# A change to a kernel

A Trainium2 kernel in raw Bass. Each change is traced through the code before it is run; then its result is given, and at the end why.

## The inputs

From the reference program:

~~~python
kernel_name = 'mk_audio_tower_d1_tok_audfeat512_r4_ba0586'
~~~

The reference program's inputs, by name, type and shape:

~~~text
x: float32 [16, 8008, 1]
L0_tok_W: float32 [128, 64]
L0_tok_pos_embed: float32 [1, 250, 128]
L0_attn_A: float32 [2, 128, 16]
L0_attn_D_skip: float32 [2, 128]
L0_attn_WB: float32 [2, 128, 16]
L0_attn_bB: float32 [2, 16]
L0_attn_WC: float32 [2, 128, 16]
L0_attn_bC: float32 [2, 16]
L0_attn_Wdt: float32 [2, 128, 128]
L0_attn_bdt: float32 [2, 128]
L0_attn_Wlin: float32 [2, 128, 128]
L0_attn_blin: float32 [2, 128]
L0_attn_Wdec: float32 [128, 128]
L0_attn_bdec: float32 [128]
L0_ffn_Wr: float32 [128, 8]
L0_ffn_br: float32 [8]
L0_ffn_W1: float32 [8, 128, 512]
L0_ffn_b1: float32 [8, 512]
L0_ffn_W2: float32 [8, 512, 128]
L0_ffn_b2: float32 [8, 128]
~~~

## The kernel

This version passes the check below. Parts that the changes do not touch are left out, as marked.

~~~python
import numpy as np
import concourse.bass as bass
from concourse import mybir
from contextlib import ExitStack
SEQS, LENGTH, CHANNELS, STATES, LAYERS = 16, 249, 128, 16, 2
PATCH, STRIDE = 64, 32
EXPERTS, HIDDEN, TOP = 8, 512, 2
PER_TILE = 2
TOK = PER_TILE * LENGTH
TILES = SEQS // PER_TILE
TOKENS = SEQS * LENGTH
SLOTS = TILES * LAYERS
GROUPS = CHANNELS // (128 // STATES)
GCH = CHANNELS // GROUPS
BANK = 512
CHUNK = 125
CHUNKS = 4
# ... lines 18 to 21 left out
BLOCKS = (TOKENS * TOP) // 128 + EXPERTS
# ... lines 23 to 25 left out
ROW = CHANNELS + 1
# ... lines 27 to 29 left out
def audio_tower(nc, x_rows, w_tok, pos, a_cols, w_dt, w_b, w_c, w_lin, w_dec, vecs, w_r, b_r, w_up, w_down,
                spread, gather, eye, before, small, places, out):
    f32, f32r, bf16, i32 = mybir.dt.float32, mybir.dt.float32r, mybir.dt.bfloat16, mybir.dt.int32
    queue = nc.dram_tensor("queue", (QUEUE_ROWS, ROW), f32, kind="Internal").ap()
    results = nc.dram_tensor("results", (TOP * RESULT, CHANNELS), f32, kind="Internal").ap()
    ALU, ACT, AX = mybir.AluOpType, mybir.ActivationFunctionType, mybir.AxisListType
    with ExitStack() as ctx:
        def sb(name, shape, dt=f32):
            return ctx.enter_context(nc.sbuf_tensor(name, shape, dt))
        def sem(name):
            return ctx.enter_context(nc.semaphore(name))
# ... lines 41 to 61 left out
        brr = sb("brr", [128, EXPERTS])
# ... lines 63 to 69 left out
        first_of = sml[:, 0:8]
        region = sml[:, 8:16]
        valid = sml[0:CHUNK, 16:20]
# ... lines 73 to 75 left out
        plc = sb("plc", [CHUNK, TOP, CHUNKS])
# ... lines 77 to 104 left out
        prob = sb("prob", E3)
        small_k = sb("small_k", [CHUNK, CHUNKS])
        top = sb("top", [CHUNK, TOP, CHUNKS])
        key = sb("key", [CHUNK, CHUNKS])
        same = sb("same", E3)
        hot = [sb(f"hot{j}", E3) for j in range(TOP)]
        left = sb("left", E3)
        taken = sb("taken", E3, bf16)
        fill = sb("fill", [128, EXPERTS])
        seat = sb("seat", E3)
        pick = sb("pick", E3)
        seat_f = sb("seat_f", [CHUNK, TOP, CHUNKS])
        seats = sb("seats", [CHUNK, TOP, CHUNKS], i32)
        staged = sb("staged", [CHUNK, TOP, CHUNKS, ROW])
        gates = sb("gates", [CHUNK, TILES, TOP, CHUNKS])
# ... lines 120 to 130 left out
        def lay(store, at, n, parts=128):
# ... lines 132 to 138 left out
        psum = ctx.enter_context(nc.psum_tensor("psum", [128, 8 * BANK], f32))
        def bank(k, n=TOK, p=128):
            return psum[0:p, k * BANK:k * BANK + n]
# ... lines 142 to 144 left out
        DT, DX, NSUM, POST, PRE = 0, 2, 5, 6, 7
        param_in, tok_in, moe_in = sem("param_in"), sem("tok_in"), sem("moe_in")
        consts = sem("consts")
        rep_dt, rep_dx = sem("rep_dt"), sem("rep_dx")
        exp_done, b_done, scan_done = sem("exp_done"), sem("b_done"), sem("scan_done")
        hc_done, nsum_done = sem("hc_done"), sem("nsum_done")
        diag_done, abs_done, zexp_done, zlog_done = (sem(n) for n in ("diag_done", "abs_done", "zexp_done", "zlog_done"))
        relu_done, lin_done, linb_done = sem("relu_done"), sem("lin_done"), sem("linb_done")
        dec_done, resid_done = sem("dec_done"), sem("resid_done")
        tok_done, h_done, cenm_done, cen_done = sem("tok_done"), sem("h_done"), sem("cenm_done"), sem("cen_done")
        sq_done, var_done, ln_done, rstd_done, y0_done = (sem(n) for n in ("sq_done", "var_done", "ln_done", "rstd_done", "y0_done"))
        wdt_done, z_done, dt_done, dx_done = (sem(n) for n in ("wdt_done", "z_done", "dt_done", "dx_done"))
        hi_done, dtlo_done, dxlo_done, s_in = sem("hi_done"), sem("dtlo_done"), sem("dxlo_done"), sem("s_in")
        wb_done, b_ready, wc_done, c_ready = (sem(n) for n in ("wb_done", "b_ready", "wc_done", "c_ready"))
        (r_cenm, r_cen, r_sq, r_var, r_ln, r_rstd, r_xn, r_logit, r_shift, r_pexp, r_step, r_mask, r_prefix, r_seats,
# ... lines 160 to 165 stand in the diff
        xg_in = [sem(f"xg_in{b}") for b in range(4)]
        goes_set = sem("goes_set")
        turned, xT_ready, goes_ready, up_copied, down_copied = (sem(n) for n in ("turned", "xT_ready", "goes_ready", "up_copied", "down_copied"))
        up_done, relu_a, relu_v, down_done, y_ready = (sem(n) for n in ("up_done", "relu_a", "relu_v", "down_done", "y_ready"))
        stored = [sem(f"stored{b}") for b in range(2)]
        yb_in = [sem(f"yb_in{b}") for b in range(4)]
        half_sum, summed = sem("half_sum"), sem("summed")
        out_done = sem("out_done")
        block = ctx.enter_context(nc.Block())
# ... lines 175 to 184 stand in the diff
            pair(2, True, False, True)
            with engine.Fori(3, TILES - 1) as t:
                pair(t, True, True, True)
# ... lines 188 to 196 stand in the diff
            return (i % 4) * 4 + i // 4
        def scatter_half(h, layer):
            return 1 - parity_of(h, layer)
        def tile_of(tensor, t):
# ... lines 201 to 213 stand in the diff
                          tok=0, h=1, cenm=2, cen=3, sq=4, var=5, lnv=6, rstd=7, normal=8)
            return at
        PARAM_DMAS = 19
        CONSTS = 2 + 4 + 1 + 2 * LAYERS + LAYERS + 5
        @block.sync
        def _(sp):
            for dst, src in ((wtok[:], w_tok), (wdt[:], w_dt), (wb16[:], w_b), (wc16[:], w_c), (vec[:], vecs),
                             (acol[:], a_cols), (pos2[:, 0, :], pos), (pos2[:, 1, :], pos), (spread_in[:], spread),
                             (gath[:], gather), (wlin[:], w_lin), (wdec[:], w_dec), (ident[:], eye), (before_in[:], before),
                             (wr[:], w_r), (brr[:], b_r), (sml[:], small), (plc[:, 0, :], places[:, 0, :]), (plc[:, 1, :], places[:, 1, :])):
# ... lines 224 to 229 left out
            for k in range(TOK, CHUNKS * CHUNK):
                none = results.rearrange("(a r) d -> a r d", r=CHUNKS * CHUNK)[:, k, :]
                sp.dma_start(none, padding[0:TOP * TILES, 0:CHANNELS]).then_inc(spare_in, 16)
            def place_split(x, par):
                first_hi, second_hi, lo_x = ((2 * x + 1, 2 * x + 2, x + 1) if isinstance(x, int) else
                                             (sp.snap(2 * x + 1), sp.snap(2 * x + 2), sp.snap(x + 1)))
                for n, (S, hi, lo, lo_done) in enumerate(((S_dt, dt_hi, dt_lo, dtlo_done), (S_dx, dx_hi, dx_lo, dxlo_done))):
                    sp.wait_ge(hi_done, (first_hi, second_hi)[n])
                    sp.dma_start(S[par][0:64, 0, :].bitcast(f32), hi[0:64, :].bitcast(f32)).then_inc(s_in, 16)
                    sp.dma_start(S[par][64:128, 1, :].bitcast(f32), hi[64:128, :].bitcast(f32)).then_inc(s_in, 16)
                    sp.wait_ge(lo_done, lo_x)
# ... lines 241 to 247 stand in the diff
            sp.wait_ge(pad_set, 3)
            for e in range(EXPERTS):
                end = sp.value_load(ends[0:1, e:e + 1], min_val=0, max_val=SPARE - 128)
                sp.dma_start(queue[bass.ds(end, 128), :], padding[:]).then_inc(padded, 16)
            sp.wait_ge(scattered, 16 * TILES * CHUNKS * TOP)
            sp.wait_ge(padded, 16 * EXPERTS)
            sp.wait_ge(spare_in, 16 * (BLOCKS - FEWEST + CHUNKS * CHUNK - TOK))
            sp.wait_ge(t_ready, 1)
            def load(m, b, free):
                if isinstance(m, int):
                    row = sp.value_load(table[0:1, 0, m:m + 1], min_val=0, max_val=QUEUE_ROWS - 128)
                else:
                    row = sp.value_load(table[0:1, 0, bass.ds(m, 1)], min_val=0, max_val=QUEUE_ROWS - 128)
                if free is not None:
                    sp.wait_ge(turned, free)
                    sp.wait_ge(goes_ready, free)
                sp.dma_start(xg[b][:], queue[bass.ds(row, 128), :]).then_inc(xg_in[b], 16)
# ... lines 265 to 282 left out
        def _(pool):
            pool.dma_start(rows[0:STRIDE, :, :], x_rows[:, :, 0:LENGTH]).then_inc(tok_in, 16)
            pool.dma_start(rows[STRIDE:PATCH, :, :], x_rows[:, :, 1:LENGTH + 1]).then_inc(tok_in, 16)
            def low_dt(x):
                pool.wait_ge(hi_done, 2 * x + 1)
                if not early(x, 1):
                    pool.wait_ge(s_in, 128 * x)
                nc.gpsimd.tensor_tensor(dt_lo[:], dt[:], dt_hi[:].bitcast(f32), ALU.subtract).then_inc(dtlo_done, 1)
            low_dt(0)
            def scatter(t, j, k):
                if j == 0 and k == 0:
                    pool.wait_ge(r_seats, t + 1)
                    pool.wait_ge(r_staged, 2 * t + 2)
                    pool.wait_ge(r_places, t + 1)
                    if not isinstance(t, int):
                        nc.gpsimd.tensor_tensor(held[:], ident[0:1, 0:1], ident[0:1, 0:1], ALU.mult)
# ... lines 299 to 306 stand in the diff
                    pool.wait_ge(scan_done, 16 * h + i + 1)
                    if not (early(h, 1) and i < 8):
                        pool.wait_ge(nsum_done, 4 * h + i // 4 - 1)
                    nc.gpsimd.tensor_tensor(hc[i % 8][:], state[i % 4][:], C[par][:], ALU.mult).then_inc(hc_done, 1)
                    if project and i == at["dt_lo"]:
                        low_dt(project[0])
                    if route[2] is not None and i in at["scatters"]:
                        scatter(route[2], scatter_half(h, layer), at["scatters"].index(i))
            run_slots(pool, slot)
            for k in range(CHUNKS):
                scatter(TILES - 3, 1, k)
            for t in (TILES - 2, TILES - 1):
                for j in range(TOP):
                    for k in range(CHUNKS):
                        scatter(t, j, k)
            def store_rows(b, m, n, before_):
# ... lines 323 to 325 left out
                nc.gpsimd.tensor_copy(goes_now[b][:], goes[:, bass.ds(m, 1)]).then_inc(goes_set, 1)
# ... lines 327 to 340 left out
        def _(act):
            nc.scalar.preload_act_table_set("natural_log_exp_and_others")
            act.wait_ge(param_in, 16 * PARAM_DMAS)
            def z_rows(x, layer):
# ... lines 345 to 347 left out
                nc.scalar.activation(zpre[:], bank(PRE), ACT.Identity, bias=bdt(layer)).then_inc(z_done, 1)
# ... lines 349 to 357 left out
            def b_rows(x, par, layer):
# ... lines 359 to 361 left out
                nc.scalar.activation(B[par][:], bank(PRE), ACT.Identity, bias=bbr(layer)).then_inc(b_ready, 1)
            def c_rows(x, par, layer):
# ... lines 364 to 366 left out
                nc.scalar.activation(C[par][:], bank(PRE), ACT.Identity, bias=bcr(layer)).then_inc(c_ready, 1)
# ... lines 368 to 381 left out
            def centred(t):
# ... lines 383 to 385 left out
                nc.scalar.copy(cen[:], bank(PRE)).then_inc(cen_done, 1)
# ... lines 387 to 389 left out
            def log_variance(t):
                act.wait_ge(var_done, t + 1)
                nc.scalar.activation(rstd[:], bank(PRE), ACT.Ln, bias=epsc).then_inc(ln_done, 1)
# ... lines 393 to 395 left out
            def relu(h):
                act.wait_ge(nsum_done, 4 * h + 4)
                nc.scalar.activation(act_y[:], bank(NSUM), ACT.Relu).then_inc(relu_done, 1)
            def lin_bias(h, layer):
                act.wait_ge(lin_done, h + 1)
                nc.scalar.activation((Y[1], lin1)[layer][:], bank(POST), ACT.Identity, bias=bln(layer)).then_inc(linb_done, 1)
            def residual(t):
                act.wait_ge(dec_done, t + 1)
                if not early(t, 1):
                    act.wait_ge(r_trh, t)
                nc.scalar.activation(h_s[:, 0:TOK], bank(POST), ACT.Identity, bias=bdec).then_inc(resid_done, 1)
            def route_centred(t, k=POST):
                act.wait_ge(r_cenm, t + 1)
                if not early(t, 1):
                    act.wait_ge(r_xn, t)
                nc.scalar.copy(rcen[:], bank(k)).then_inc(r_cen, 1)
# ... lines 412 to 414 left out
            def route_log(t, k=POST):
                act.wait_ge(r_var, t + 1)
                nc.scalar.activation(rrstd[:], bank(k), ACT.Ln, bias=epsc).then_inc(r_ln, 1)
            def route_rstd(t):
                act.wait_ge(r_ln, t + 1)
                nc.scalar.activation(rrstd[:], rrstd[:], ACT.Exp, scale=-0.5).then_inc(r_rstd, 1)
            def route_exp(t):
                act.wait_ge(r_shift, t + 1)
                nc.scalar.activation(prob[:], prob[:], ACT.Exp).then_inc(r_pexp, 1)
            def route_htok(t):
                act.wait_ge(r_trh, t + 1)
                nc.scalar.copy(htok[:, bass.ds(t, 1), :].rearrange("p t n -> p (t n)"), bank(PRE, 512, CHUNK)).then_inc(r_htok, 1)
            def route_staged(t):
                act.wait_ge(r_trx, t + 1)
                if not early(t, 1):
                    act.wait_ge(scattered, 128 * t)
                for j in range(TOP):
                    nc.scalar.copy(staged[:, j, :, 0:CHANNELS],
                                   bank(PRE, 512, CHUNK).rearrange("p (k d) -> p k d", k=CHUNKS)).then_inc(r_staged, 1)
# ... lines 434 to 439 left out
                z_log(x)
                high_dt(x)
                high_dx(x)
            h_rows(0)
            centred(0)
            squared(0)
# ... lines 446 to 453 stand in the diff
                    if not (early(h, 1) and i < 4):
                        act.wait_ge(scan_done, 16 * h + i - 3)
                    nc.scalar.activation(decay[i % 4][:, :, 1:LENGTH],
                                         bank(DT + i % 2).rearrange("p (b t) -> p b t", b=PER_TILE)[:, :, 1:LENGTH],
                                         ACT.Exp, scale=acol[:, layer, group(i):group(i) + 1]).then_inc(exp_done, 1)
                    if after:
                        t, l = after
# ... lines 461 to 466 left out
                    if route[0] is not None:
# ... lines 468 to 530 left out
            def relus(b, n):
                act.wait_ge(up_done, n)
                for f in (0, 1):
                    ins = nc.scalar.activation(hid[b][:, f, :], up_out(b, f), ACT.Relu,
                                               bias=up_w[b][:, HIDDEN + f:HIDDEN + f + 1])
                ins.then_inc(relu_a, 1)
            def copy_up(m, b):
# ... lines 538 to 542 left out
                nc.scalar.copy(up_w[b][:], up_all[:, bass.ds(e, 1), :].rearrange("p e n -> p (e n)")).then_inc(up_copied, 1)
# ... lines 544 to 560 left out
            with act.Fori(0, TILES) as t:
# ... lines 562 to 564 left out
                act.dma_start(tile[:, 0:3 * CHUNK, :].rearrange("a (k p) d -> p (a k) d", k=3),
                              yb[:, bass.ds(t, 1), 0, 0:3, :].rearrange("p t k d -> p (t k) d")).then_inc(out_done, 16)
                act.dma_start(tile[:, 3 * CHUNK:TOK, :].rearrange("a p d -> p (a d)"),
                              yb[0:CHUNK_TOK[3], bass.ds(t, 1), 0, 3, :].rearrange("p t d -> p (t d)")).then_inc(out_done, 16)
            act.wait_ge(out_done, 16 * 2 * TILES)
        @block.vector
        def _(dve):
            nc.vector.memset(mean_w[:], 1.0 / CHANNELS).then_inc(consts, 1)
            for k in range(4):
                nc.vector.memset(decay[k][:, :, 0:1], 0.0).then_inc(consts, 1)
            nc.vector.memset(padding[:, 0:CHANNELS], 0.0).then_inc(pad_set, 1)
            nc.vector.memset(padding[:, CHANNELS:ROW].bitcast(i32), NOWHERE).then_inc(pad_set, 1)
            nc.vector.memset(h_s[:, TOK:CHUNKS * CHUNK], 0.0).then_inc(consts, 1)
            nc.vector.memset(xn[:, TOK:CHUNKS * CHUNK], 0.0).then_inc(consts, 1)
# ... lines 579 to 581 left out
            nc.vector.tensor_copy(fill[:], region).then_inc(consts, 1)
            nc.vector.tensor_scalar(cen_w[:], ident[:], 1.0 / CHANNELS, None, ALU.subtract).then_inc(consts, 1)
            nc.vector.tensor_copy(spreadr[:], spread_in[:]).then_inc(consts, 1)
            for l in range(LAYERS):
                nc.vector.tensor_scalar(dskip[:, l, :], ident[:], dsk(l), None, ALU.mult).then_inc(consts, 1)
                for wide, narrow in ((wb, wb16), (wc, wc16)):
                    nc.vector.tensor_copy(wide[:, l, :, :],
                                          narrow[:, l, :].unsqueeze(2).to_broadcast([128, STATES, GCH])).then_inc(consts, 1)
            def normal(t, h):
                dve.wait_ge(rstd_done, t + 1)
                if h is not None:
                    dve.wait_ge(diag_done, h + 1)
                nc.vector.tensor_tensor(Y[0][:], cen[:], rstd[:], ALU.mult).then_inc(y0_done, 1)
            def step(x):
                dve.wait_ge(zlog_done, x + 1)
                if not early(x, 1):
                    dve.wait_ge(dtlo_done, x)
                nc.vector.scalar_tensor_tensor(out=dt[:], in0=zpre[:], scalar=0.0, in1=zexp[:], op0=ALU.max,
                                               op1=ALU.add).then_inc(dt_done, 1)
            def step_times_y(x, layer):
                dve.wait_ge(dt_done, x + 1)
                nc.vector.tensor_tensor(dx[:], dt[:], Y[layer][:], ALU.mult).then_inc(dx_done, 1)
            def low_dx(x):
                dve.wait_ge(hi_done, 2 * x + 2)
# ... lines 606 to 619 stand in the diff
                return a.unsqueeze(1).to_broadcast(E3)
            def route_norm(t):
                dve.wait_ge(r_rstd, t + 1)
# ... lines 623 to 698 stand in the diff
                        dve.wait_ge(hc_done, 16 * h + i - 3)
                    nc.vector.tensor_tensor_scan(state[i % 4][:], decay[i % 4][:].rearrange("p b t -> p (b t)"),
                                                 bank(DX + i % 3), 0.0, ALU.mult, ALU.add).then_inc(scan_done, 1)
                    if embed is not None and i == at["normal"]:
                        normal(embed, h)
                    if project:
                        x, l, _ = project
                        if i == at["dt"]:
                            step(x)
                        if i == at["dx"]:
                            step_times_y(x, l)
# ... lines 710 to 725 stand in the diff
                ins.then_inc(t_step, 1)
                dve.wait_ge(t_step, count[0])
            nblk, upto, start, here, tmp = (a[:] for a in tab8)
            nc.vector.tensor_copy(ends[:], fill[:]).then_inc(pad_set, 1)
            link(nc.vector.tensor_tensor(nblk, fill[:], region, ALU.subtract))
            link(nc.vector.tensor_scalar(blocks_i[:], nblk, 127.0, None, ALU.add))
            link(nc.vector.tensor_scalar(blocks_i[:], blocks_i[:], 7, None, ALU.logical_shift_right))
            link(nc.vector.tensor_copy(nblk, blocks_i[:]))
            link(nc.vector.memset(here, 1.0))
            link(nc.vector.tensor_tensor_scan(upto, here, nblk, 0.0, ALU.mult, ALU.add))
            link(nc.vector.tensor_tensor(start, upto, nblk, ALU.subtract))
            link(nc.vector.tensor_scalar(here, start, number, None, ALU.is_le))
            link(nc.vector.tensor_scalar(nblk, upto, number, None, ALU.is_gt))
            link(nc.vector.tensor_tensor(here, here, nblk, ALU.mult))
            link(nc.vector.tensor_scalar(tmp, start, number, -128.0, ALU.subtract, ALU.mult))
# ... lines 741 to 747 left out
            nc.vector.tensor_reduce(tab[:, 1:2], tmp, AX.X, ALU.add).then_inc(t_cols, 1)
            dve.wait_ge(t_rows, 1)
            nc.vector.tensor_copy(table[:].rearrange("a c m -> a (c m)"), bank(4, 2 * BLOCKS, 1)).then_inc(t_ready, 1)
            dve.wait_ge(moe_in, 32)
            dve.wait_ge(t_ready, 1)
            def copy_down(e, b):
                nc.vector.tensor_copy(down_w[b][:], down_all[:, bass.ds(e, 1), :].rearrange("p e n -> p (e n)")).then_inc(down_copied, 1)
            def copy_goes(m, q, nth):
                dve.wait_ge(xg_in[q], 16 * nth)
                nc.vector.tensor_copy(goes[:, bass.ds(m, 1)], xg[q][:, CHANNELS:ROW].bitcast(i32)).then_inc(goes_ready, 1)
            def relus(b, n):
                dve.wait_ge(up_done, n)
                for f in (2, 3):
                    ins = nc.vector.tensor_scalar(hid[b][:, f, :], up_out(b, f),
                                                  up_w[b][:, HIDDEN + f:HIDDEN + f + 1], 0.0, ALU.add, ALU.max)
                ins.then_inc(relu_v, 1)
            def finish(b, n, before_):
# ... lines 765 to 767 left out
                nc.vector.tensor_tensor(ysb[b][:], bank(4 + b, 128), down_w[b][:, HIDDEN:DOWN],
                                        ALU.add).then_inc(y_ready, 1)
# ... lines 770 to 794 left out
            def combine(t, fetched, q):
                dve.wait_ge(yb_in[q], fetched)
                for choice in range(TOP):
                    if choice:
                        dve.wait_ge(half_sum, t + 1)
                    for k in range(CHUNKS):
# ... lines 801 to 803 left out
                        ins = nc.vector.scalar_tensor_tensor(
# ... lines 805 to 812 left out
        def _(pe):
# ... lines 814 to 829 left out
            def project_dt(x, layer, ready, embed=None, staged_tiles=None):
# ... lines 831 to 834 left out
                else:
                    pe.wait_ge(linb_done, ready)
                if not early(x, 1):
                    pe.wait_ge(c_ready, x)
                if embed is not None:
                    pe.wait_ge(ln_done, embed + 1)
                nc.tensor.matmul(bank(PRE), wdt[:, layer, :], Y[layer][:], start=True, stop=True).then_inc(wdt_done, 1)
# ... lines 842 to 849 left out
            def linear(h, layer, route=(None, None)):
                pe.wait_ge(relu_done, h + 1)
                if route[1] is not None:
                    pe.wait_ge(r_shift, route[1] + 1)
                if route[0] is not None and not early(route[0], 1):
                    pe.wait_ge(r_seats, route[0])
                nc.tensor.matmul(bank(POST), wlin[:, layer, :], act_y[:], start=True, stop=True).then_inc(lin_done, 1)
            def decode(h, t):
                pe.wait_ge(linb_done, h + 1)
                nc.tensor.matmul(bank(POST), wdec[:], lin1[:], start=True, stop=False)
                nc.tensor.matmul(bank(POST), ident[:], tile_of(hT, t), start=False, stop=True).then_inc(dec_done, 1)
            def skip_term(h, layer):
                if not early(h, 1):
                    pe.wait_ge(relu_done, h)
                for quad in range(4):
                    ins = nc.tensor.matmul(psum[32 * quad:32 * quad + 32, NSUM * BANK:NSUM * BANK + TOK],
                                           dskip[:, layer, 32 * quad:32 * quad + 32], Y[layer][:], start=True, stop=False)
                ins.then_inc(diag_done, 1)
            def sum_states(h, k):
                pe.wait_ge(hc_done, 16 * h + 4 * k + 4)
                for i in range(4 * k, 4 * k + 4):
                    quad = group(i) // 4
                    ins = nc.tensor.matmul(psum[32 * quad:32 * quad + 32, NSUM * BANK:NSUM * BANK + TOK],
                                           gath[:, group(i) % 4, :], hc[i % 8][:], start=False, stop=(k == 3))
                ins.then_inc(nsum_done, 1)
            def route_centre(t):
                pe.wait_ge(resid_done, t + 1)
                nc.tensor.matmul(bank(POST), cen_w[:], h_s[:, 0:TOK], start=True, stop=True).then_inc(r_cenm, 1)
            def route_variance(t):
                pe.wait_ge(r_sq, t + 1)
                nc.tensor.matmul(bank(POST), mean_w[:], rsq[:], start=True, stop=True).then_inc(r_var, 1)
            def route_logits(t):
                pe.wait_ge(r_xn, t + 1)
                for k in range(CHUNKS):
                    ins = nc.tensor.matmul(psum[0:CHUNK, POST * BANK + EXPERTS * k:POST * BANK + EXPERTS * (k + 1)],
                                           xn[:, CHUNK * k:CHUNK * (k + 1)], wr[:], start=True, stop=True)
                ins.then_inc(r_logit, 1)
            def route_turn_h(t, prepared=None):
                if prepared is not None:
                    pe.wait_ge(c_ready, prepared)
                for k in range(CHUNKS):
                    ins = nc.tensor.transpose(psum[0:CHUNK, PRE * BANK + 128 * k:PRE * BANK + 128 * (k + 1)],
                                              h_s[:, CHUNK * k:CHUNK * (k + 1)], ident[:])
                ins.then_inc(r_trh, 1)
            def route_turn_x(t):
                pe.wait_ge(r_xn, t + 1)
                pe.wait_ge(r_htok, t + 1)
                for k in range(CHUNKS):
# ... lines 898 to 907 stand in the diff
                    for q in range(k):
                        nc.tensor.matmul(dst, onesb[:, 0:CHUNK], taken[:, q, :], start=(q == 0), stop=False)
                    nc.tensor.matmul(dst, beforeb[:], taken[:, k, :], start=(k == 0), stop=True)
                for q in range(CHUNKS):
                    ins = nc.tensor.matmul(psum[:, at0 + 64:at0 + 64 + EXPERTS], onesb[:], taken[:, q, :], start=(q == 0),
                                           stop=(q == CHUNKS - 1))
                ins.then_inc(r_prefix, 1)
            tokens(0, None)
            centre(0)
            variance(0)
# ... lines 918 to 925 stand in the diff
                    g = group(i)
                    if not (early(h, 1) and i < 2):
                        pe.wait_ge(exp_done, 16 * h + i - 1)
                    nc.tensor.matmul(bank(DT + i % 2), spreadr[:, g % 8, :], S_dt[par][:, g // 8, :], start=True,
                                     stop=True).then_inc(rep_dt, 1)
                    if not (early(h, 1) and i < 3):
                        pe.wait_ge(scan_done, 16 * h + (i - 2 if i >= 3 else (0, -2, -1)[i]))
                    nc.tensor.matmul(bank(DX + i % 3), spreadr[:, g % 8, :], S_dx[par][:, g // 8, :], start=True,
                                     stop=True).then_inc(rep_dx, 1)
                    if after and i == at["sum3"]:
# ... lines 936 to 938 left out
                    if after:
                        t, l = after
                        if i == at["lin"]:
                            linear(h - 1, l, route)
                        if i == at["dec"] and l == 1:
                            decode(h - 1, t)
                    if i in (7, 11, 15):
                        sum_states(h, i // 4 - 1)
                    if route[0] is not None and i == at["r_cenm"]:
# ... lines 948 to 961 stand in the diff
                        if i == at["cenm"]:
                            centre(embed)
                        if i == at["var"]:
                            variance(embed)
                    if project:
                        x, l, ready = project
                        if i == at["wdt"]:
                            project_dt(x, l, ready, embed if late else None,
                                       route[1] + 1 if late and route[1] is not None else route[0])
# ... lines 971 to 974 left out
            run_slots(pe, slot)
# ... lines 976 to 981 left out
            pe.wait_ge(r_seats, TILES - 1)
# ... lines 983 to 987 left out
            pe.wait_ge(r_staged, 2 * TILES - 2)
# ... lines 989 to 992 left out
            for c in range(2):
                ins = nc.tensor.matmul(psum[0:1, 4 * BANK + c * BLOCKS:4 * BANK + (c + 1) * BLOCKS], tab[0:BLOCKS, c:c + 1],
                                       ident[0:BLOCKS, 0:BLOCKS], start=True, stop=True)
            ins.then_inc(t_rows, 1)
            def turn_x(q, nth, m):
                pe.wait_ge(xg_in[q], 16 * nth)
                nc.tensor.transpose(bank(6 + q % 2, 128), xg[q][:, 0:CHANNELS], ident[:]).then_inc(turned, 1)
            def up(b, m):
                pe.wait_ge(xT_ready, m + 1)
                pe.wait_ge(up_copied, m + 1)
                for f in range(FCH):
                    ins = nc.tensor.matmul(up_out(b, f),
                                           up_w[b][:, 128 * f:128 * (f + 1)], xT[b][:], start=True, stop=True)
                ins.then_inc(up_done, 1)
            def down(b, m):
# ... lines 1008 to 1010 left out
                for f in range(FCH):
                    ins = nc.tensor.matmul(bank(4 + b, 128), hid[b][:, f, :],
                                           down_w[b][:, 128 * f:128 * (f + 1)], start=(f == 0), stop=(f == FCH - 1))
                ins.then_inc(down_done, 1)
# ... lines 1015 to 1036 left out
    at = lambda n: g["L0_attn_" + n]
# ... lines 1038 to 1048 left out
    before = np.triu(np.ones((CHUNK, CHUNK), np.float32), 1)
# ... lines 1050 to 1079 left out
~~~

## The check

Each version is built for the chip and then run in the instruction-level simulator with its race detector on. The run must end, and the outputs must be finite and agree with the reference within bounds. A version can fail by a data race, a semaphore race, a deadlock, NaN or inf, wrong values, a read of memory that it has not written, or a refusal by the build. The simulator fills memory that was never written with NaN and refuses most reads of bytes that still belong to an earlier tile.

## Change 1, to the kernel above

~~~diff
--- before.py
+++ after.py
@@ -160,6 +160,7 @@
          r_trh, r_htok, r_trx, r_staged, r_places) = (sem("r_" + n) for n in (
              "cenm", "cen", "sq", "var", "ln", "rstd", "xn", "logit", "shift", "pexp", "step", "mask", "prefix", "seats",
              "trh", "htok", "trx", "staged", "places"))
+        r_filled = sem("r_filled")
         r_pick, r_sum, r_moved = (sem("r_" + n) for n in ("pick", "sum", "moved"))
         scattered, spare_in, pad_set, padded = (sem(n) for n in ("scattered", "spare_in", "pad_set", "padded"))
         t_step, t_cols, t_rows, t_ready = (sem(n) for n in ("t_step", "t_cols", "t_rows", "t_ready"))
@@ -175,10 +176,10 @@
         def run_slots(engine, slot):
             def pair(t, a, b, c):
                 slot(2 * t - 1, layer=0, after=(t - 2, 1), project=(2 * t, 1, 2 * t - 2), late=False, embed=t + 1 if a else None,
-                     route=(t - 2, None, t - 3 if b else None))
+                     route=(t - 2, None, t - 3 if b else None, t - 3 if b else None))
                 if c:
                     slot(2 * t, layer=1, after=(t, 0), project=(2 * t + 1, 0, t + 2), late=False, embed=None,
-                         route=(None, t - 2, t - 3 if b else None))
+                         route=(None, t - 2, t - 3 if b else None, None))
             slot(0, layer=0, after=None, project=(1, 0, 2), late=True, embed=1)
             slot(1, layer=0, after=(0, 0), project=(2, 1, 1), late=True, embed=2)
             slot(2, layer=1, after=(1, 0), project=(3, 0, 3), late=False, embed=None)
@@ -188,9 +189,9 @@
             pair(TILES - 1, False, True, False)
             h = 2 * TILES - 2
             slot(h, layer=1, after=(TILES - 1, 0), project=(h + 1, 1, h), late=True, embed=None,
-                 route=(None, TILES - 3, TILES - 4))
+                 route=(None, TILES - 3, TILES - 4, None))
             slot(h + 1, layer=1, after=(TILES - 2, 1), project=None, late=False, embed=None,
-                 route=(TILES - 2, None, TILES - 3))
+                 route=(TILES - 2, None, TILES - 3, TILES - 3))
         def parity_of(h, layer):
             return h % 2 if isinstance(h, int) else 1 - layer
         def group(i):
@@ -201,13 +202,16 @@
             return tensor[:, bass.ds(t * TOK, TOK)]
         def early(x, n):
             return isinstance(x, int) and x < n
-        def place(late):
+        def place(late, seating):
             at = dict(wdt=0, z=1, abs=2, wb=3, exp=3, b=4, ln=4, dt=5, wc=5, c=6, dt_hi=6, dx=6, dt_lo=7, dx_hi=8, dx_lo=9,
                       sum3=2, relu=4, diag=6, lin=8, lin_b=9, dec=10, resid=12,
                       tok=9, h=10, cenm=12, cen=13, sq=13, var=14, lnv=14, rstd=15, normal=15)
             at.update(r_cenm=13, r_cen=14, r_sq=15,
-                      r_var=1, r_ln=2, r_rstd=3, r_xn=4, r_logit=6, r_shift=6, r_pexp=7, r_prob=8, r_top1=9, r_top2=10,
-                      scatters=(0, 3, 6, 9), r_mask=11, r_trh=9, r_htok=10, r_trx=10, r_staged=12, r_prefix=12, r_seats=14)
+                      r_var=1, r_ln=2, r_rstd=3, r_xn=4, r_logit=5, r_pexp=7, r_trh=9, r_htok=10, r_trx=10, r_staged=12,
+                      r_prefix=0,
+                      r_chain={**{n: 5.5 + n / 2 for n in range(3)}, **{n: 7.5 + (n - 3) / 2 for n in range(3, 19)}},
+                      r_seat_chain={n: 1.5 + (n - 19) / 2 for n in range(19, 24)},
+                      scatters=(6, 8, 10, 12) if seating else (0, 3, 6, 9))
             if late:
                 at.update(wdt=10, z=11, wb=11, abs=12, b=12, wc=12, exp=13, ln=14, c=14, dt=15, dx=15, dt_hi=15, dt_lo=15,
                           dx_hi=15, dx_lo=15, r_trh=3, r_htok=4, r_trx=5, r_staged=9, scatters=(0, 2, 4, 6),
@@ -241,7 +245,7 @@
                     sp.dma_start(S[par][64:128, 0, :].bitcast(f32), lo[0:64, :].bitcast(f32)).then_inc(s_in, 16)
                     sp.dma_start(S[par][0:64, 1, :].bitcast(f32), lo[64:128, :].bitcast(f32)).then_inc(s_in, 16)
             place_split(0, 0)
-            def slot(h, layer, after, project, late, embed, route=(None, None, None)):
+            def slot(h, layer, after, project, late, embed, route=(None,) * 4):
                 if project:
                     place_split(project[0], 1 - parity_of(h, layer))
             run_slots(sp, slot)
@@ -299,8 +303,8 @@
                 n = CHUNK_TOK[k]
                 nc.gpsimd.indirect_dma_start(out=queue, out_offset=bass.IndirectOffsetOnAxis(ap=seats[0:n, j, k:k + 1], axis=0),
                                              in_=staged[0:n, j, k, :], in_offset=None).then_inc(scattered, 16)
-            def slot(h, layer, after, project, late, embed, route=(None, None, None)):
-                at = place(late)
+            def slot(h, layer, after, project, late, embed, route=(None,) * 4):
+                at = place(late, route[3] is not None)
                 par = parity_of(h, layer)
                 pool.wait_ge(c_ready, h + 1)
                 for i in range(GROUPS):
@@ -446,8 +450,8 @@
             log_variance(0)
             inverse_std(0)
             prepare(0, 0, 0)
-            def slot(h, layer, after, project, late, embed, route=(None, None, None)):
-                at = place(late)
+            def slot(h, layer, after, project, late, embed, route=(None,) * 4):
+                at = place(late, route[3] is not None)
                 par = parity_of(h, layer)
                 for i in range(GROUPS):
                     act.wait_ge(rep_dt, 16 * h + i + 1)
@@ -606,14 +610,6 @@
                 if not early(x, 1):
                     dve.wait_ge(s_in, 128 * x)
                 nc.vector.tensor_tensor(dx_lo[:], dx[:], dx_hi[:].bitcast(f32), ALU.subtract).then_inc(dxlo_done, 1)
-            STEPS = 18
-            def linker(t, n):
-                count = [n]
-                def link(ins):
-                    count[0] += 1
-                    ins.then_inc(r_step, 1)
-                    dve.wait_ge(r_step, t * STEPS + count[0])
-                return link
             def over_experts(a):
                 return a.unsqueeze(2).to_broadcast(E3)
             def over_chunks(a):
@@ -623,76 +619,98 @@
                 if not early(t, 1):
                     dve.wait_ge(r_trx, t)
                 nc.vector.tensor_tensor(xn[:, 0:TOK], rcen[:], rrstd[:], ALU.mult).then_inc(r_xn, 1)
-            def route_shift(t, k=POST):
-                link = linker(t, 0)
-                dve.wait_ge(r_logit, t + 1)
-                lg = bank(k, CHUNKS * EXPERTS, CHUNK).rearrange("p (k e) -> p k e", k=CHUNKS)
-                link(nc.vector.tensor_tensor(prob[:], lg, over_chunks(brr[0:CHUNK, :]), ALU.add))
-                link(nc.vector.tensor_reduce(small_k[:], prob[:], AX.X, ALU.max))
-                nc.vector.tensor_tensor(prob[:], prob[:], over_experts(small_k[:]), ALU.subtract).then_inc(r_shift, 1)
-            def route_prob(t):
-                link = linker(t, 2)
-                dve.wait_ge(r_pexp, t + 1)
-                link(nc.vector.tensor_reduce(small_k[:], prob[:], AX.X, ALU.add))
-                link(nc.vector.reciprocal(small_k[:], small_k[:]))
-                link(nc.vector.tensor_tensor(prob[:], prob[:], over_experts(small_k[:]), ALU.mult))
-            def choose(link, j, of, n):
-                link(nc.vector.tensor_reduce(top[:, j, :], of[:], AX.X, ALU.max))
-                link(nc.vector.tensor_tensor(same[:], of[:], over_experts(top[:, j, :]), ALU.is_equal))
-                link(nc.vector.tensor_tensor(same[:], same[:], over_chunks(first_of[0:CHUNK, :]), ALU.mult))
-                link(nc.vector.tensor_reduce(key[:], same[:], AX.X, ALU.max))
-                link(nc.vector.tensor_tensor(hot[j][:], over_chunks(first_of[0:CHUNK, :]), over_experts(key[:]), ALU.is_equal))
-            def route_top1(t):
-                link = linker(t, 5)
-                choose(link, 0, prob, 5)
-            def route_top2(t):
-                link = linker(t, 10)
-                link(nc.vector.scalar_tensor_tensor(out=left[:], in0=hot[0][:], scalar=-2.0, in1=prob[:], op0=ALU.mult, op1=ALU.add))
-                choose(link, 1, left, 11)
-            def route_mask(t):
-                link = linker(t, 16)
-                nc.vector.tensor_copy(gates[:, bass.ds(t, 1), :, :].rearrange("p t j k -> p (t j k)"),
-                                      top[:].rearrange("p j k -> p (j k)"))
-                link(nc.vector.tensor_tensor(same[:], hot[0][:], hot[1][:], ALU.add))
-                if not early(t, 1):
-                    dve.wait_ge(r_prefix, t)
-                nc.vector.tensor_tensor(taken[:], same[:], over_experts(valid), ALU.mult).then_inc(r_mask, 1)
-            def route_seats(t, k=POST):
-                link = linker(t, 17)
-                dve.wait_ge(r_prefix, t + 1)
-                rank = bank(k, CHUNKS * EXPERTS, CHUNK).rearrange("p (k e) -> p k e", k=CHUNKS)
-                link(nc.vector.tensor_tensor(seat[:], rank, over_chunks(fill[0:CHUNK, :]), ALU.add))
-                total = psum[:, k * BANK + 64:k * BANK + 64 + EXPERTS]
-                nc.vector.tensor_tensor(fill[:], fill[:], total, ALU.add)
-                if not early(t, 1):
-                    dve.wait_ge(scattered, 128 * t)
-                for j in range(TOP):
-                    ins = nc.vector.tensor_tensor((pick, same)[j][:], hot[j][:], seat[:], ALU.mult)
-                ins.then_inc(r_pick, 1)
-                dve.wait_ge(r_pick, t + 1)
-                for j in range(TOP):
-                    ins = nc.vector.tensor_reduce(seat_f[:, j, :], (pick, same)[j][:], AX.X, ALU.add)
-                nc.vector.tensor_copy(staged[:, :, :, CHANNELS:ROW].bitcast(i32), plc[:].unsqueeze(3)).then_inc(r_places, 1)
-                ins.then_inc(r_sum, 1)
-                dve.wait_ge(r_sum, t + 1)
-                nc.vector.tensor_copy(seats[:], seat_f[:]).then_inc(r_seats, 1)
-                dve.wait_ge(r_places, t + 1)
-                nc.vector.tensor_scalar(plc[:], plc[:], float(CHUNKS * CHUNK), None, ALU.add).then_inc(r_moved, 1)
+            def route_op(t, n):
+                if n in LINKED:
+                    dve.wait_ge(r_step, t * STEPS + LINKED[n])
+                nv, fo = nc.vector, over_chunks(first_of[0:CHUNK, :])
+                j, of = (0, prob) if n < 11 else (1, left)
+                if n == 0:
+                    dve.wait_ge(r_logit, t + 1)
+                    lg = bank(POST, CHUNKS * EXPERTS, CHUNK).rearrange("p (k e) -> p k e", k=CHUNKS)
+                    nv.tensor_tensor(prob[:], lg, over_chunks(brr[0:CHUNK, :]), ALU.add).then_inc(r_step, 1)
+                elif n == 1:
+                    nv.tensor_reduce(small_k[:], prob[:], AX.X, ALU.max).then_inc(r_step, 1)
+                elif n == 2:
+                    nv.tensor_tensor(prob[:], prob[:], over_experts(small_k[:]), ALU.subtract).then_inc(r_shift, 1)
+                elif n == 3:
+                    dve.wait_ge(r_pexp, t + 1)
+                    nv.tensor_reduce(small_k[:], prob[:], AX.X, ALU.add).then_inc(r_step, 1)
+                elif n == 4:
+                    nv.reciprocal(small_k[:], small_k[:]).then_inc(r_step, 1)
+                elif n == 5:
+                    nv.tensor_tensor(prob[:], prob[:], over_experts(small_k[:]), ALU.mult).then_inc(r_step, 1)
+                elif n in (6, 12):
+                    nv.tensor_reduce(top[:, j, :], of[:], AX.X, ALU.max).then_inc(r_step, 1)
+                elif n in (7, 13):
+                    nv.tensor_tensor(same[:], of[:], over_experts(top[:, j, :]), ALU.is_equal).then_inc(r_step, 1)
+                elif n in (8, 14):
+                    nv.tensor_tensor(same[:], same[:], fo, ALU.mult).then_inc(r_step, 1)
+                elif n in (9, 15):
+                    nv.tensor_reduce(key[:], same[:], AX.X, ALU.max).then_inc(r_step, 1)
+                elif n in (10, 16):
+                    nv.tensor_tensor(hot[j][:], fo, over_experts(key[:]), ALU.is_equal).then_inc(r_step, 1)
+                elif n == 11:
+                    nv.scalar_tensor_tensor(out=left[:], in0=hot[0][:], scalar=-2.0, in1=prob[:], op0=ALU.mult,
+                                            op1=ALU.add).then_inc(r_step, 1)
+                elif n == 17:
+                    nv.tensor_copy(gates[:, bass.ds(t, 1), :, :].rearrange("p t j k -> p (t j k)"),
+                                   top[:].rearrange("p j k -> p (j k)"))
+                    nv.tensor_tensor(same[:], hot[0][:], hot[1][:], ALU.add).then_inc(r_step, 1)
+                elif n == 18:
+                    if not early(t, 1):
+                        dve.wait_ge(r_prefix, t)
+                    nv.tensor_tensor(taken[:], same[:], over_experts(valid), ALU.mult).then_inc(r_mask, 1)
+                elif n == 19:
+                    dve.wait_ge(r_prefix, t + 1)
+                    rank = bank(POST, CHUNKS * EXPERTS, CHUNK).rearrange("p (k e) -> p k e", k=CHUNKS)
+                    nv.tensor_tensor(seat[:], rank, over_chunks(fill[0:CHUNK, :]), ALU.add).then_inc(r_step, 1)
+                elif n == 20:
+                    nv.tensor_tensor(fill[:], fill[:], psum[:, POST * BANK + 64:POST * BANK + 64 + EXPERTS], ALU.add).then_inc(r_filled, 1)
+                    for choice in range(TOP):
+                        ins = nv.tensor_tensor((pick, same)[choice][:], hot[choice][:], seat[:], ALU.mult)
+                    ins.then_inc(r_pick, 1)
+                elif n == 21:
+                    dve.wait_ge(r_pick, t + 1)
+                    for choice in range(TOP):
+                        ins = nv.tensor_reduce(seat_f[:, choice, :], (pick, same)[choice][:], AX.X, ALU.add)
+                    ins.then_inc(r_sum, 1)
+                elif n == 22:
+                    if not early(t, 1):
+                        dve.wait_ge(scattered, 128 * t)
+                    dve.wait_ge(r_sum, t + 1)
+                    nv.tensor_copy(staged[:, :, :, CHANNELS:ROW].bitcast(i32), plc[:].unsqueeze(3)).then_inc(r_places, 1)
+                    nv.tensor_copy(seats[:], seat_f[:]).then_inc(r_seats, 1)
+                elif n == 23:
+                    dve.wait_ge(r_places, t + 1)
+                    nv.tensor_scalar(plc[:], plc[:], float(CHUNKS * CHUNK), None, ALU.add).then_inc(r_moved, 1)
+            LINKED = {1: 1, 2: 2, 4: 3, 5: 4}
+            LINKED.update({n: n - 1 for n in range(6, 19)})
+            LINKED[20] = 18
+            OPS = 24
+            STEPS = 18
             normal(0, None)
             step(0)
             step_times_y(0, 0)
             low_dx(0)
-            def slot(h, layer, after, project, late, embed, route=(None, None, None)):
-                at = place(late)
+            def slot(h, layer, after, project, late, embed, route=(None,) * 4):
+                at = place(late, route[3] is not None)
                 par = parity_of(h, layer)
                 def drive(i):
                     dve.wait_ge(rep_dx, 16 * h + i + 1)
                     nc.vector.tensor_tensor(bank(DX + i % 3), bank(DX + i % 3), B[par][:], ALU.mult).then_inc(b_done, 1)
+                def chain(ops, t, i, half):
+                    for n, where in ops.items():
+                        if where == i + half / 2:
+                            route_op(t, n)
                 dve.wait_ge(b_ready, h + 1)
                 drive(0)
                 for i in range(GROUPS):
                     if i + 1 < GROUPS:
                         drive(i + 1)
+                    if route[1] is not None:
+                        chain(at["r_chain"], route[1], i, 0)
+                    if route[3] is not None:
+                        chain(at["r_seat_chain"], route[3], i, 0)
                     dve.wait_ge(exp_done, 16 * h + i + 1)
                     dve.wait_ge(b_done, 16 * h + i + 1)
                     if not (early(h, 1) and i < 4):
@@ -710,16 +728,21 @@
                         if i == at["dx_lo"]:
                             low_dx(x)
                     if route[1] is not None:
-                        t = route[1]
-                        for name, job in (("r_xn", route_norm), ("r_shift", route_shift), ("r_prob", route_prob),
-                                          ("r_top1", route_top1), ("r_top2", route_top2), ("r_mask", route_mask),
-                                          ("r_seats", route_seats)):
-                            if i == at[name]:
-                                job(t)
+                        if i == at["r_xn"]:
+                            route_norm(route[1])
+                        chain(at["r_chain"], route[1], i, 1)
+                    if route[3] is not None:
+                        chain(at["r_seat_chain"], route[3], i, 1)
             run_slots(dve, slot)
-            for t in (TILES - 2, TILES - 1):
-                for job in (route_norm, route_shift, route_prob, route_top1, route_top2, route_mask, route_seats):
-                    job(t)
+            for n in range(19):
+                if n == 0:
+                    route_norm(TILES - 2)
+                route_op(TILES - 2, n)
+            for n in range(19, OPS):
+                route_op(TILES - 2, n)
+            route_norm(TILES - 1)
+            for n in range(OPS):
+                route_op(TILES - 1, n)
             count = [0]
             def link(ins):
                 count[0] += 1
@@ -898,10 +921,8 @@
                     ins = nc.tensor.transpose(psum[0:CHUNK, PRE * BANK + 128 * k:PRE * BANK + 128 * (k + 1)],
                                               xn[:, CHUNK * k:CHUNK * (k + 1)], ident[:])
                 ins.then_inc(r_trx, 1)
-            def route_prefix(t, h=None):
+            def route_prefix(t):
                 pe.wait_ge(r_mask, t + 1)
-                if h is not None:
-                    pe.wait_ge(linb_done, h)
                 at0 = POST * BANK
                 for k in range(CHUNKS):
                     dst = psum[0:CHUNK, at0 + EXPERTS * k:at0 + EXPERTS * (k + 1)]
@@ -918,8 +939,8 @@
             project_dt(0, 0, 1)
             project_b(0, 0)
             project_c(0, 0)
-            def slot(h, layer, after, project, late, embed, route=(None, None, None)):
-                at = place(late)
+            def slot(h, layer, after, project, late, embed, route=(None,) * 4):
+                at = place(late, route[3] is not None)
                 par = parity_of(h, layer)
                 pe.wait_ge(s_in, 128 * (h + 1))
                 for i in range(GROUPS):
@@ -948,14 +969,14 @@
                         route_centre(route[0])
                     if route[1] is not None:
                         for name, job in (("r_var", route_variance), ("r_logit", route_logits), ("r_trh", route_turn_h),
-                                          ("r_trx", route_turn_x), ("r_prefix", route_prefix)):
+                                          ("r_trx", route_turn_x)):
                             if i == at[name]:
                                 if job is route_turn_h:
                                     job(route[1], h + 1 if late else h + 2)
-                                elif job is route_prefix:
-                                    job(route[1], h)
                                 else:
                                     job(route[1])
+                    if route[3] is not None and i == at["r_prefix"]:
+                        route_prefix(route[3])
                     if embed is not None:
                         if i == at["tok"]:
                             tokens(embed, (h + 1 if late else h + 2))
~~~

### Trace

1. The diff, hunk by hunk.
   - Adds semaphore `r_filled`.
   - `run_slots`: `route` gains a fourth entry. It is t-3 in odd slots from 5 on and TILES-3 in slot 15; otherwise it is None.
   - `place(late, seating)`: r_logit moves 6→5 and r_prefix 12→0. Vector routing becomes `r_chain` and `r_seat_chain`, and seating slots scatter at (6, 8, 10, 12).
   - sync, Pool, ACT: only the signature and the `place` call change.
   - Vector: the linker and route functions become `route_op(t, n)`, n = 0..23, writing prob, small_k, top, same, key, hot, left, gates, taken, seat, fill, pick, seat_f, seats, staged and plc; the tail is rewritten.
   - PE: `route_prefix` loses its `linb_done` wait and moves to i=0 of the next slot, bank POST.

2. Slot map, TILES = 8. Tile t has ops 0..18 in slot 2t+4 (`route[1]`) and ops 19..23 in slot 2t+5 (`route[3]`). Tile 0: slot 4, from `pair(2, True, False, True)`, then slot 5, the first Fori trip. Tile 3: slots 10 and 11. Tile 5: slot 14 (late) and slot 15. Tiles 6 and 7 run in the tail. Every tile gets each op once, and up to t = 4 tile t+1 starts in slot 2t+6, after tile t ends.

3. Are the float positions all hit? Ops 0, 1, 2 sit at 5.5, 6.0, 6.5; op 3 at 7.5; op 18 at 7.5 + 15/2 = 15.0; ops 19..23 at 1.5, 2.0, 2.5, 3.0, 3.5. Halves are exact in binary, and `where == i + half / 2` covers both halves of i = 0..15. None is skipped.

4. Does `r_step` still total STEPS = 18? Increments: ops 0, 1 give 2; ops 3, 4, 5 reach 5; 6..10 reach 10; 11 reaches 11; 12..16 reach 16; 17 reaches 17; 19 reaches 18. LINKED: op 1 waits 1, op 2 waits 2, op 4 waits 3, op 5 waits 4, op 6 waits 5, op 18 waits 17, op 20 waits 18. Each is the producer's value. For tile 1 op 1 waits 19, reached only by tile 1's op 0. All increments come from Vector in program order, so no other increment can meet these waits.

5. Vector's reads after its own writes need a wait or an explicit drain: the Trainium skill's VectorE page says that the DRAIN after every DVE op does not make a same-engine read-after-write safe. Op 3 reads prob after `r_pexp`. Op 17 copies top after r_step 16, later than op 12. Op 20 reads seat after 18. Op 21 waits `r_pick`; op 22 waits `r_sum` before copying seat_f. Op 23 waits `r_places` before rewriting plc.

6. Nobody waits on `r_filled`: is fill read stale by the next tile's op 19? Op 20 issues the fill add before the two pick multiplies; the second carries `r_pick`, and op 21 waits on it. The PSUM page describes the VectorE queue as strict FIFO, and the code already covers several instructions with the last one's increment (`ins.then_inc(r_pick, 1)`, after two multiplies). Fill is therefore complete before op 21, a tile ahead of its next reader. The final `ends` copy is behind tile 7's op 21 too. For plc, `r_moved` goes unwaited, yet the next op 22 follows many r_step waits on later Vector instructions.

7. Does the postponed `same` collide? Op 20 writes `same` as the second product after op 18 read it; `r_prefix` ≥ t+1 in op 19 implies `r_mask`, so that read is done. The next tile's op 7 follows op 21 by a slot. Hot is next rewritten in slot 2t+6, after op 20 has read it. Taken is rewritten by op 18 only after `r_prefix` ≥ t; the prefix of tile t-1 runs in slot 2t+3.

8. The removed wait: can `route_prefix` write POST while ACT still reads it for `lin_bias`? In slot h (odd), prefix at i=0 stands before `project_dt`, so that function's `linb_done` wait comes too late. The previous POST reader is lin_b at i=9 of slot h-1. PE at i=0 runs `pe.wait_ge(exp_done, 16 * h + i - 1)`, that is 16h-1: the exp of i=14 in slot h-1, behind lin_b on ACT's strict FIFO. At h=5 this is 79, i=14 of slot 4. At h=15 it is 239; slot 14 also awaits `linb_done` ≥ 14 in its late `project_dt`. Closed by the exp_done line. The call site of lin_b is left out, but `lin_b=9` is printed.

9. The other side of POST: `linear` at i=8 of slot h waits `r_seats` ≥ route[0]. In slot 5 route[0] = 1, so tile 0's op 22 is done, which follows both reads of POST by ops 19 and 20. In slot 15 route[0] = 6, so tile 5 is done. Slot 3 skips the wait with int 0; nothing was seated yet. In even slots, logits at i=5 follow `r_xn` (hence `r_ln`), and `linear` waits `r_shift`, after op 0's read. No POST writer stands between prefix and `linear`.

10. Deadlock? In slot 4, PE at i=5 issues rep_dx 5 before logits waits `r_xn`; Vector reaches i=4 needing only that rep_dx, so it proceeds. Op 0 at 5.5 waits `r_logit`, whose PE producer precedes rep i=6, and drive(6) must wait for that too: a straight line. Op 3 at 7.5 waits `r_pexp`; ACT's exp at i=7 needs op 2 at 6.5. In slot 5, prefix at i=0 waits op 18 from slot 4, and op 19 at 1.5 waits prefix. Pool's scatter at i=6 needs op 22 from i=3. Op 22 of tile t waits scattered 128t, whose last DMAs issue by i=9 of slot 2t+4 (late: i=6). No cycle.

11. DMA hazards: seats and the last staged column are rewritten in op 22 after `scattered` ≥ 128t. Tile 0 in the Fori trip has a symbolic t and waits 0, harmless. Pool waits `r_seats` t+1, `r_staged` 2t+2 and `r_places` t+1 before j=0, k=0. Half parity: odd slot gives j=0, even gives j=1, and tile 5's j=1 falls to the Pool tail.

12. Vector's tail keeps the old order: norm and all ops for tile 6, then tile 7. Tile 6's op 22 waits 768, met after the Pool tail's four scatters. PE's calls there are partly left out; the printed `r_seats` wait keeps its meaning. New operands repeat old shapes, and op 20's add has one PSUM input, which the PSUM page permits.

13. Weighing: no step leaves a fault. The riskiest new access is the prefix write to POST at i=0 without `linb_done`; the `exp_done` wait at the top of the PE iteration closes it. The forecast is a pass, with residual doubt on the unprinted tail.

Verdict before the run: it passes the check (chance of passing: 88 in 100).

### Result

The version passed the check.

## Why change 1 passed

A near version deadlocked:

~~~text
DeadlockException: Deadlock detected!
simulate(): machine quiescent with 27 timeline(s) still parked — deadlock:
  Core 0: PL waits for DVE, DVE waits for PL.
  The program has branches, so an instruction said to be still to come may never run.
  Core 0: PL is stuck at I-1200 (EventSemaphore, just before kernel.py:304): r_seats (Sem154) is 5 and must be >= 6. DVE I-4043 (TensorCopy, kernel.py:682) would add 1, but comes 61 instructions after I-3929, where DVE is stuck; 1 more instruction would add to it.
  Core 0: DVE is stuck at I-3929 (TensorScalarPtr, kernel.py:718): hc_done (Sem109) 
~~~

From that version to this one (the hunks that bear on the fault; 6 others are left out):

~~~diff
--- before.py
+++ after.py
@@ -190,7 +190,7 @@
             h = 2 * TILES - 2
             slot(h, layer=1, after=(TILES - 1, 0), project=(h + 1, 1, h), late=True, embed=None,
-                 route=(None, TILES - 3, TILES - 4))
+                 route=(None, TILES - 3, TILES - 4, None))
             slot(h + 1, layer=1, after=(TILES - 2, 1), project=None, late=False, embed=None,
-                 route=(TILES - 2, None, TILES - 3))
+                 route=(TILES - 2, None, TILES - 3, TILES - 3))
         def parity_of(h, layer):
             return h % 2 if isinstance(h, int) else 1 - layer
@@ -212,5 +212,5 @@
                       r_chain={**{n: 5.5 + n / 2 for n in range(3)}, **{n: 7.5 + (n - 3) / 2 for n in range(3, 19)}},
                       r_seat_chain={n: 1.5 + (n - 19) / 2 for n in range(19, 24)},
-                      scatters=(6, 8, 10, 12) if layer == 0 else (0, 3, 6, 9))
+                      scatters=(6, 8, 10, 12) if seating else (0, 3, 6, 9))
             if late:
                 at.update(wdt=10, z=11, wb=11, abs=12, b=12, wc=12, exp=13, ln=14, c=14, dt=15, dx=15, dt_hi=15, dt_lo=15,
@@ -304,6 +304,6 @@
                 nc.gpsimd.indirect_dma_start(out=queue, out_offset=bass.IndirectOffsetOnAxis(ap=seats[0:n, j, k:k + 1], axis=0),
                                              in_=staged[0:n, j, k, :], in_offset=None).then_inc(scattered, 16)
-            def slot(h, layer, after, project, late, embed, route=(None, None, None)):
-                at = place(late, layer)
+            def slot(h, layer, after, project, late, embed, route=(None,) * 4):
+                at = place(late, route[3] is not None)
                 par = parity_of(h, layer)
                 pool.wait_ge(c_ready, h + 1)
@@ -710,6 +710,6 @@
                     if route[1] is not None:
                         chain(at["r_chain"], route[1], i, 0)
-                    if route[2] is not None and layer == 0:
-                        chain(at["r_seat_chain"], route[2], i, 0)
+                    if route[3] is not None:
+                        chain(at["r_seat_chain"], route[3], i, 0)
                     dve.wait_ge(exp_done, 16 * h + i + 1)
                     dve.wait_ge(b_done, 16 * h + i + 1)
@@ -732,6 +732,6 @@
                             route_norm(route[1])
                         chain(at["r_chain"], route[1], i, 1)
-                    if route[2] is not None and layer == 0:
-                        chain(at["r_seat_chain"], route[2], i, 1)
+                    if route[3] is not None:
+                        chain(at["r_seat_chain"], route[3], i, 1)
             run_slots(dve, slot)
             for n in range(19):
@@ -976,6 +976,6 @@
                                 else:
                                     job(route[1])
-                    if route[2] is not None and layer == 0 and i == at["r_prefix"]:
-                        route_prefix(route[2])
+                    if route[3] is not None and i == at["r_prefix"]:
+                        route_prefix(route[3])
                     if embed is not None:
                         if i == at["tok"]:
~~~

The easiest place to break is slot 15. It is called with `layer=1` and `project=None`, yet it is the only slot that can seat tile 5: tile 5's ops 0..18 run in slot 14, and the Vector tail covers only tiles 6 and 7. This version names that duty outright: slot 15's route is `(TILES - 2, None, TILES - 3, TILES - 3)`. Vector's seat chain, PE's `route_prefix` and the scatter positions all test `route[3] is not None`.

For the seat chain and `route_prefix` the near version tested `route[2] is not None and layer == 0` instead. That holds for slots 5, 7, 9, 11 and 13, which seat tiles 0..4, and fails for slot 15. So `r_seats` stops at 5, which is the value in the message. Pool's slot 15 still scatters `route[2]` = 5, from i=0 because layer 1 chose `(0, 3, 6, 9)`, and waits for 6. Pool stops issuing `hc` products, so Vector sticks on `hc_done`. The next `r_seats` increment lies 61 instructions past that point, likely tile 6's in the tail, and the message counts one more.

The deciding rule comes from the code: a wait needs its increment to be issued, by an instruction that can be reached. The message confirms the pair Pool and Vector. Chip behaviour: not run.

The trace in hindsight. Step 2 decided it: it maps tile 5 to slots 14 and 15 and finds each op issued once. Steps 10 and 11 complete it with Pool's waits and the scatter halves. The trace does not remark that slot 15 has `layer=1`, the point on which the near version fell.

Step 7 is false for the tail: "The next tile's op 7 follows op 21 by a slot" and "Hot is next rewritten in slot 2t+6". Tiles 6 and 7 both run in the Vector tail with no slot between them; there op 22's `r_sum` wait, after op 21, orders the reuse. That step's "the prefix of tile t-1 runs in slot 2t+3" fails for tile 7 as well: there is no slot 17, and tile 6's prefix must follow its op 18 in the tail; op 18's `r_prefix` wait still protects `taken`.

Step 8 placed `lin_bias` on a left-out ACT call site, using the printed `lin_b=9`, and step 12 left part of PE's tail open. The pass settles both for the simulator only.

To carry over. When a stage of work is moved to a later slot and gated by a condition, list every slot in which its consumer waits, the hand-written last ones included, and check that the condition still lets the increment waited for there be issued, by an instruction that can be reached. Here `layer == 0` missed slot 15, where an explicit `route[3]` did not.
